# A change to a kernel

A Trainium2 kernel in raw Bass. Each change is traced through the code before it is run; then its result is given, and at the end why.

## The inputs

From the reference program:

~~~python
kernel_name = 'mk_flamingo_gated_d1_seqx_r8_f01f62'
~~~

The reference program's inputs, by name, type and shape:

~~~text
x: float32 [4, 256, 256]
fside_BxS2xS2_0: float32 [4, 256, 256]
ctx_1024: float32 [4, 256, 128]
g_xattn: float32 [1]
g_ffn: float32 [1]
L0_ffn_expert_wealth: float32 [8]
L0_ffn_conf_W: float32 [8, 256]
L0_ffn_conf_b: float32 [8]
L0_ffn_base_gate: float32 [256, 896]
L0_ffn_base_up: float32 [256, 896]
L0_ffn_base_down: float32 [896, 256]
L0_ffn_gate_A: float32 [8, 256, 64]
L0_ffn_gate_B: float32 [8, 64, 896]
L0_ffn_up_A: float32 [8, 256, 64]
L0_ffn_up_B: float32 [8, 64, 896]
L0_ffn_down_A: float32 [8, 896, 64]
L0_ffn_down_B: float32 [8, 64, 256]
~~~

## The kernel

This version passes the check below. Parts that the changes do not touch are left out, as marked.

~~~python
from contextlib import ExitStack
import concourse.bass as bass
from concourse import mybir
ALU = mybir.AluOpType
ACT = mybir.ActivationFunctionType
F32 = mybir.dt.float32
F32R = mybir.dt.float32r
I32 = mybir.dt.int32
U32 = mybir.dt.uint32
BF16 = mybir.dt.bfloat16
AX_X = mybir.AxisListType.X
P = 128
# ... lines 13 to 17 left out
GE = 2
# ... lines 19 to 21 left out
def products_of(m):
    def split_product(outs, hi, lo, whi, wlo, first, last):
        n = len(outs)
        for i in range(n):
            m.matmul(outs[i], hi, whi[i], start=first, stop=False, skip_group_check=True)
        for i in range(n):
            m.matmul(outs[i], hi, wlo[i], start=False, stop=False, skip_group_check=True)
        for i in range(n):
            ins = m.matmul(outs[i], lo, whi[i], start=False, stop=last, skip_group_check=True)
        return ins
    return split_product
def build(nc, x, fside, ctxw, g_xattn, g_ffn, wealth, conf_W, conf_b,
          base_gate, base_up, base_down, gate_A, gate_B, up_A, up_B, down_A, down_B, xn, gun, yg, out):
    NB, S, H = x.shape
    I2 = ctxw.shape[2]
    E, _, R = gate_A.shape
    I = base_gate.shape[1]
    ER = E * R
    SCALING = 16.0 / 64.0
    TB = S // P
    NT = NB * TB
    HC, EC, IC = H // P, ER // P, I // P
    IH = I // 2
    K = 2
    NG = K * NT
    PAIRS = NG * P
    G = E // GE
# ... lines 49 to 52 left out
    LATE = 2
    assert TB == 2 and HC == 2 and I2 == P and ER == 512 and IH <= 512 and fside.shape[1] == S
    stack = ExitStack()
    with stack:
        def sem(name):
            return stack.enter_context(nc.semaphore(name))
        def sb(name, shape, dt=F32, scope=stack):
            return scope.enter_context(nc.sbuf_tensor(name, shape, dt))
# ... lines 61 to 69 left out
        WdB = sb("WdB", [P, E, H], F32R)
        RING, RW = 4, 512
        raw = sb("raw", [P, RING, RW])
# ... lines 73 to 81 left out
        WB = sb("WB", [P, 2, E, I], F32R, wb_scope)
        base_scope = ExitStack()
        Wbase_hi = sb("Wbase_hi", [P, 2, HC, I], F32R, base_scope)
        Wbase_lo = sb("Wbase_lo", [P, 2, HC, I], F32R, base_scope)
        part1 = ExitStack()
        with part1:
# ... lines 88 to 135 left out
            slot = s1("slot", [P, NG, G])
# ... lines 137 to 176 left out
        with part2:
# ... lines 178 to 180 left out
            xT_hi = s2("xT_hi", [P, HC, P], F32R)
            xT_lo = s2("xT_lo", [P, HC, P], F32R)
            xa = s2("xa", [P, 2, GE, R])
# ... lines 184 to 187 left out
            gb = s2("gb", [P, I])
            hbuf = s2("hbuf", [P, I])
            hT_hi = s2("hT_hi", [P, IC, P], F32R)
            hT_lo = s2("hT_lo", [P, IC, P], F32R)
            zb = s2("zb", [P, GE, R])
# ... lines 193 to 195 left out
            nil = raw[:, 0, 0:H]
            icount = raw[:, 2:4, :].rearrange("p a w -> p (a w)")[:, 0:NT * P].bitcast(I32)
            latet = s2("latet", [P, LATE])
            onehot = s2("onehot", [P, LATE, NT * P], F32R)
        base_scope.close()
# ... lines 201 to 208 stand in the diff
            yr = sb("yr", [P, K, NT, H], F32, part3)
            y_hi = sb("y_hi", [P, LATE, H], F32R, part3)
            y_lo = sb("y_lo", [P, LATE, H], F32R, part3)
# ... lines 212 to 215 left out
        with psum:
            pG = ps("pG", [P, 2, 512], F32, psum)
            pU = ps("pU", [P, 2, 512], F32, psum)
            pT = ps("pT", [P, 2, 512], F32, psum)
            pY = ps("pY", [P, 512], F32, psum)
            pX = ps("pX", [P, 512], F32, psum)
# ... lines 222 to 225 left out
        d_raw = [sem(f"d_raw{i}") for i in range(RING)]
        s_ident, s_identb, s_tiebreak, s_expo = sem("s_ident"), sem("s_identb"), sem("s_tiebreak"), sem("s_expo")
        s_whi, s_wlo = sem("s_whi"), sem("s_wlo")
# ... lines 229 to 238 left out
        s_made, s_copied = sem("s_made"), sem("s_copied")
# ... lines 240 to 245 left out
        s_before, s_onesb, s_iota = sem("s_before"), sem("s_onesb"), sem("s_iota")
        s_before0 = sem("s_before0")
# ... lines 248 to 254 stand in the diff
        s_xT, s_xhi, s_xlo = sem("s_xT"), sem("s_xhi"), sem("s_xlo")
        s_A, s_xac, s_xaT, s_xahi, s_xalo = sem("s_A"), sem("s_xac"), sem("s_xaT"), sem("s_xahi"), sem("s_xalo")
        s_g, s_u, s_silu, s_h = sem("s_g"), sem("s_u"), sem("s_silu"), sem("s_h")
        s_hT, s_hhi, s_hlo = sem("s_hT"), sem("s_hhi"), sem("s_hlo")
        s_Wd = sem("s_Wd")
        s_down, s_zc, s_zT, s_zhi, s_zlo, s_y, s_yc = (sem("s_down"), sem("s_zc"), sem("s_zT"), sem("s_zhi"), sem("s_zlo"),
                                                       sem("s_y"), sem("s_yc"))
        d_rows = [[sem(f"d_rows{b}_{k}") for k in range(K)] for b in range(NB)]
# ... lines 263 to 267 left out
        chunks = []
        def view(n):
            return raw[:, n % RING, :]
        def add(moves, hi, lo, width):
            chunks.append((moves, hi, lo, width))
        def add_rows(source, hi, lo):
            for i in range(2):
                cols = slice(i * IH, (i + 1) * IH)
                add([(view(len(chunks))[:, 0:IH], source[:, cols])], hi[:, cols], lo[:, cols], IH)
        for gu, w in enumerate((base_gate, base_up)):
# ... lines 278 to 284 left out
        for gu, w in enumerate((gate_B, up_B)):
            for g in range(G):
                add_rows(w[GE * g:GE * (g + 1)].rearrange("e r i -> (e r) i"), WB[:, gu, GE * g, :], WB[:, gu, GE * g + 1, :])
        CH_B = len(chunks)
# ... lines 289 to 291 left out
        CH_DA = len(chunks)
# ... lines 293 to 295 left out
        CH_1 = len(chunks)
        for c0 in range(0, IC, 2):
            c1 = min(c0 + 2, IC)
            w = (c1 - c0) * H
            add([(view(len(chunks))[:, 0:w].rearrange("p (c h) -> p c h", h=H),
                  base_down[c0 * P:c1 * P, :].rearrange("(c p) h -> p c h", p=P))],
                Wd_hi[:, c0:c1, 0:H], Wd_lo[:, c0:c1, 0:H], w)
        NCH = len(chunks)
        landed = []
        for n in range(NCH):
            landed.append((landed[n - RING] if n >= RING else 0) + 16 * len(chunks[n][0]))
        PRE = NT - 2
        def results(b, k):
            g0 = (k * NT + TB * b) * P
            return yg[g0:g0 + TB * P, :].rearrange("(t p) h -> p t h", p=P)
        def late_bank(b):
            return (pG[:, 1, :], pU[:, 1, :], pT[:, 0, :], pT[:, 1, :])[b]
# ... lines 313 to 316 left out
        def is_mixed(j):
            return isinstance(j, int) and j < G
        def at(i, n=1):
# ... lines 320 to 325 stand in the diff
            return slice(0, 4) if i == 0 else slice(4, IC)
        def h_bank(i):
# ... lines 328 to 330 left out
        def _(sp):
            xv = x.rearrange("b (j p) h -> p (b j) h", p=P)
            for b in range(NB):
                sp.dma_start(xs_all[:, 2 * b:2 * b + 2, :], xv[:, 2 * b:2 * b + 2, :]).then_inc(d_x[b], 16)
            for b in range(NB):
                sp.wait_ge(d_x[b], 16)
            for n, (moves, _, _, _) in enumerate(chunks):
                if n >= RING:
# ... lines 339 to 368 stand in the diff
            sp.wait_ge(d_y, 16 * (PT - LATE))
            for b in range(NB):
                for k in range(K):
                    sp.dma_start(yr[:, k, TB * b:TB * (b + 1), :], results(b, k)).then_inc(d_rows[b][k], 16)
            ov = out.rearrange("b (j p) h -> b p j h", p=P)
            for b in range(NB):
                sp.wait_ge(s_sum, b + 1)
                sp.dma_start(ov[b], xs_all[:, TB * b:TB * (b + 1), :]).then_inc(d_out, 16)
            sp.wait_ge(d_out, 16 * NB)
        @block.gpsimd
        def _(pool):
# ... lines 380 to 402 left out
            def split_lo(n):
                _, hi, lo, width = chunks[n]
                src = raw[:, n % RING, 0:width]
                if n >= CH_DA:
                    src = src.rearrange("p (c h) -> p c h", h=H)
                pool.wait_ge(s_whi, n + 1)
                g.tensor_tensor(lo, src, hi, ALU.subtract).then_inc(s_wlo, 1)
            lo_done = [0]
            def lo(count):
                for _ in range(count):
                    split_lo(lo_done[0])
                    lo_done[0] += 1
            pool.wait_ge(s_expo, 2)
            exponents = expo[:, :].unsqueeze(1).to_broadcast([P, HC, 2])
            def rstd_of(b):
                pool.wait_ge(s_var, b + 1)
                vs = mv[:, TB * b:TB * (b + 1), 1]
                g.tensor_scalar(vs, vs, LN_EPS, None, ALU.add).then_inc(s_eps, 1)
# ... lines 421 to 428 left out
            def rstd2_of(b):
                pool.wait_ge(s_var2, b + 1)
                vs = mv2[:, TB * b:TB * (b + 1), 1]
                g.tensor_scalar(vs, vs, LN_EPS, None, ALU.add).then_inc(s_eps2, 1)
# ... lines 433 to 437 left out
            lo(1)
            roots(0)
            lo(4)
            roots(1)
            lo(1)
            roots(2)
            rstd_of(3)
            lo(5)
            roots2(0)
            roots(3)
            lo(3)
            roots2(1)
            lo(2)
            rstd2_of(0)
            lo(2)
            roots2(2)
            lo(1)
            roots2(3)
            lo(3)
            rstd2_of(1)
            lo(1)
# ... lines 459 to 465 stand in the diff
                g.indirect_dma_start(out=xin[:, :], out_offset=None, in_=xn,
                                     in_offset=bass.IndirectOffsetOnAxis(ap=tok[:, j:j + 1], axis=0)).then_inc(d_xin, 16)
            def gather_base(j):
# ... lines 469 to 475 stand in the diff
                g.indirect_dma_start(out=yg, out_offset=bass.IndirectOffsetOnAxis(ap=dest[:, j:j + 1], axis=0),
                                     in_=yb[:, :], in_offset=None).then_inc(d_y, 16)
# ... lines 478 to 482 left out
            gather(2)
            for i in range(3):
# ... lines 485 to 491 stand in the diff
                g.iota(icount[:, :], pattern=[[1, NT * P]], base=0, channel_multiplier=0).then_inc(s_prep, 1)
                g.tensor_copy(latet[:, :], tok[:, PT - LATE:PT]).then_inc(s_prep, 1)
                pool.wait_ge(s_prep, 1)
                for i in range(LATE):
                    g.indirect_dma_start(out=yg, out_offset=bass.IndirectOffsetOnAxis(ap=dest[:, PT - LATE + i:PT - LATE + i + 1], axis=0),
                                         in_=nil[:, :], in_offset=None).then_inc(d_nil, 16)
            def late_onehot(i):
                pool.wait_ge(s_prep, 3)
                g.tensor_scalar(onehot[:, i, :], icount[:, :], latet[:, i:i + 1], None, ALU.is_equal).then_inc(s_onehot, 1)
# ... lines 501 to 512 stand in the diff
                pool.wait_ge(s_out1, TB * (b + 1))
                pool.wait_ge(s_second, b + 1)
                bt = slice(TB * b, TB * (b + 1))
                g.tensor_tensor(xs_all[:, bt, :], xs_all[:, bt, :], yr[:, 1, bt, :], ALU.add).then_inc(s_both, 1)
        @block.scalar
        def _(act):
# ... lines 519 to 525 left out
            def split(count, end=CH_1):
                for _ in range(count):
                    if done[0] >= end:
                        break
                    n = done[0]
                    _, hi, _, width = chunks[n]
                    src = raw[:, n % RING, 0:width]
                    if n >= CH_DA:
                        src = src.rearrange("p (c h) -> p c h", h=H)
                    act.wait_ge(d_raw[n % RING], landed[n])
                    a.copy(hi, src).then_inc(s_whi, 1)
                    done[0] += 1
# ... lines 538 to 563 left out
            def w_row(b):
# ... lines 565 to 567 left out
                a.copy(rowb[:, 0, :], A[4 + b][:, 0:S]).then_inc(s_wrow, 1)
            def c_row(b):
# ... lines 570 to 572 left out
                a.copy(rowb[:, 1, :], A[4 + b][:, 0:S]).then_inc(s_crow, 1)
# ... lines 574 to 587 left out
            def resid(b):
                act.wait_ge(s_x2, TB * (b + 1))
                a.copy(xs_all[:, TB * b:TB * (b + 1), :].rearrange("p t h -> p (t h)"), A[b][:, :]).then_inc(s_resid, 1)
            def x2_hi(b):
                act.wait_ge(s_x2Tp, b + 1)
                a.dma_start(xn[b * S:(b + 1) * S, :].rearrange("(t p) h -> p t h", p=P), q1[:, b, 0:2, :]).then_inc(d_xn, 16)
                a.copy(x2T_hi[:, b].rearrange("p c s -> p (c s)"), A[4 + b][:, :]).then_inc(s_x2hi, 1)
            def unit_out(u):
                t, gu, i = unit_of(u)
                act.wait_ge(s_made, u + 1)
                k = u // 2
                if u == 0:
                    act.wait_ge(s_mm1, NB)
                if k >= 3 and i == 0:
                    act.wait_ge(d_bn[k % 3], 16 * (k // 3))
                a.copy(brow[:, k % 3, i * IH:(i + 1) * IH], unit_bank(u)[:, 0:IH]).then_inc(s_copied, 1)
                if i == 1:
                    act.wait_ge(s_copied, u + 1)
                    a.dma_start(gun[t * P:(t + 1) * P, gu * I:(gu + 1) * I], brow[:, k % 3, :]).then_inc(d_bn[k % 3], 16)
# ... lines 607 to 649 left out
            split(1)
# ... lines 651 to 655 left out
            unit_out(3)
            unit_out(4)
            split(1)
            c_row(3)
            split(1)
            unit_out(5)
            resid(2)
            split(2)
            x2_hi(2)
            unit_out(6)
            split(1)
            unit_out(7)
            resid(3)
            split(1)
            x2_hi(3)
# ... lines 671 to 702 stand in the diff
                    act.wait_ge(s_xaT, j)
                if is_mixed(j):
                    for e in range(GE):
                        ins = a.activation(xa[:, :, e, :], pX[:, H:2 * H].rearrange("p (a e r) -> p a e r", a=2, e=GE)[:, :, e, :],
                                           ACT.Copy, scale=mask[:, j, e:e + 1])
                else:
                    ins = a.activation(xa[:, :, :, :], pX[:, H:H + P].rearrange("p (a r) -> p a r", a=2).unsqueeze(2).to_broadcast([P, 2, GE, R]),
                                       ACT.Copy, scale=SCALING)
                ins.then_inc(s_xac, 1)
            def xa_hi(j, first=False):
                act.wait_ge(s_xaT, j + 1)
                if not first:
                    act.wait_ge(s_g, j)
                    act.wait_ge(s_u, j)
                a.copy(xaT_hi[:, :, :].rearrange("p a q -> p (a q)"), pX[:, H:H + 2 * P]).then_inc(s_xahi, 1)
            def expert(j):
                if is_mixed(j):
                    return GE * j
                return act.value_load(eid[0:1, at(j)], min_val=0, max_val=E - 1)
            def down_A_expert(j, i, e):
                if isinstance(j, int) and j == 0:
                    act.wait_ge(s_wlo, CH_DA)
                else:
                    act.wait_ge(s_down, j)
                to, w = ((Wd_hi, WdA_hi), (Wd_lo, WdA_lo))[i]
                a.copy(to[:, :, H:down_cols(j)], w[:, :, at(e, GE if is_mixed(j) else 1), :].rearrange("p c a r -> p c (a r)")).then_inc(s_Wd, 1)
            def silu(j):
                act.wait_ge(s_gadd, j)
                a.activation(gb[:, :], gb[:, :], ACT.Silu).then_inc(s_silu, 1)
            def h_hi(j, i, first=False):
# ... lines 733 to 735 left out
                a.copy(hT_hi[:, h_chunks(i), :].rearrange("p c q -> p (c q)"), h_bank(i)).then_inc(s_hhi, 1)
# ... lines 737 to 746 left out
            def z_hi(j, first=False):
                act.wait_ge(s_zT, j + 1)
                if not first:
                    act.wait_ge(s_y, j)
                a.copy(zT_hi[:, :], z_bank(j)).then_inc(s_zhi, 1)
            def y_out(j, first=False):
                act.wait_ge(s_y, j + 1)
                if not first:
                    act.wait_ge(d_y, 16 * j)
                a.copy(yb[:, :], pY[:, 0:H]).then_inc(s_yc, 1)
            def tile(j, back2=True, back3=True, last=False):
                e = expert(j - 1)
                down_A_expert(j - 1, 0, e)
                if back2:
                    z_hi(j - 2, not back3)
                if not last:
                    x_hi(j + 1)
                h_hi(j - 1, 0, not back2)
                down_A_expert(j - 1, 1, e)
                if back2:
                    y_out(j - 2, not back3)
                h_hi(j - 1, 1)
                if not last:
                    xa_out(j + 1)
                silu(j)
# ... lines 772 to 794 stand in the diff
            def late_hi(j, source):
                i = j - (PT - LATE)
                act.wait_ge(s_y, j + 1)
# ... lines 798 to 808 left out
            z_out(PT - 1, bank=pU[:, 0, 0:R])
# ... lines 810 to 814 left out
            late_hi(PT - 1, pG[:, 0, 0:H])
        @block.vector
        def _(dve):
# ... lines 818 to 844 left out
            def x_norm(b):
                dve.wait_ge(s_rstd, b + 1)
                for t in range(TB * b, TB * (b + 1)):
                    v.tensor_scalar(q1[:, b, t % TB, :], xs_all[:, t, :], mv[:, t, 0:1], rstd[:, t:t + 1],
                                    ALU.subtract, ALU.mult).then_inc(s_xn, 1)
# ... lines 850 to 905 left out
            def x1_rows(b):
# ... lines 907 to 914 left out
                v.tensor_tensor(xv_, xv_, xs_all[:, 2 * b:2 * b + 2, :], ALU.add).then_inc(s_x1, 1)
# ... lines 916 to 922 left out
            def x1_norm(b):
                dve.wait_ge(s_rstd2, b + 1)
                for t in range(TB * b, TB * (b + 1)):
                    v.tensor_scalar(q1[:, b, t % TB, :], A[b][:, t % TB * H:(t % TB + 1) * H], mv2[:, t, 0:1], rstd2[:, t:t + 1],
                                    ALU.subtract, ALU.mult).then_inc(s_x2, 1)
            def x2_lo(b):
                dve.wait_ge(s_x2hi, b + 1)
                v.tensor_tensor(x2T_lo[:, b].rearrange("p c s -> p (c s)"), A[4 + b][:, :],
                                x2T_hi[:, b].rearrange("p c s -> p (c s)"), ALU.subtract).then_inc(s_x2lo, 1)
            def cW_out():
# ... lines 933 to 935 left out
                v.tensor_tensor(cWT_lo[:, :, :], pc, cWT_hi[:, :, :], ALU.subtract).then_inc(s_cWT, 1)
# ... lines 937 to 1001 left out
            v.tensor_tensor(bids[:, :, :], A[1][:, 0:NT * E].rearrange("p (t e) -> p t e", t=NT), row(0), ALU.add).then_inc(s_logit, 1)
# ... lines 1003 to 1006 left out
            for k in range(K):
# ... lines 1008 to 1015 left out
                else:
                    v.tensor_tensor(dif[:, :], best[:, 0, :], best[:, 1, :], ALU.subtract).then_inc(s_dif, 1)
# ... lines 1018 to 1075 left out
            v.tensor_scalar(mask[:, :, 0], sorted_[:, 2, 0:G], -SCALING, SCALING, ALU.mult, ALU.add)
            link(v.scalar_tensor_tensor(out=destf[:, :], in0=sorted_[:, 0, :], scalar=float(P), in1=sorted_[:, 1, :],
                                        op0=ALU.mult, op1=ALU.add))
            link(v.tensor_tensor(sorted_[:, 3, :], sorted_[:, 3, :], fpad[:, :], ALU.mult))
            link(v.tensor_tensor(destf[:, :], destf[:, :], fpad[:, :], ALU.add))
            link(v.tensor_tensor(destf[:, :], destf[:, :], sorted_[:, 3, :], ALU.subtract))
            link(v.tensor_copy(dest[:, :], destf[:, :]))
            v.tensor_scalar(tok[:, :], dest[:, :], NT * P - 1, None, ALU.bitwise_and).then_inc(s_plan, 1)
# ... lines 1084 to 1088 left out
            for i in range(3):
                ins = v.tensor_copy(lateb[:, :, i, :], lates[:, :, :])
                if i < 2:
                    link(ins)
# ... lines 1093 to 1098 stand in the diff
            dve.wait_ge(s_share, 3)
# ... lines 1100 to 1107 stand in the diff
                                xaT_hi[:, :, :].rearrange("p a q -> p (a q)"), ALU.subtract).then_inc(s_xalo, 1)
            def halves(ap):
                return ap.rearrange("p (a i) -> p a i", a=2)
            def g_add(j, slot):
# ... lines 1112 to 1122 stand in the diff
                v.tensor_tensor(hbuf[:, :], hbuf[:, :], gb[:, :], ALU.mult).then_inc(s_h, 1)
            def h_lo(j, i):
                dve.wait_ge(s_hhi, 2 * j + i + 1)
                v.tensor_tensor(hT_lo[:, h_chunks(i), :].rearrange("p c q -> p (c q)"), h_bank(i),
                                hT_hi[:, h_chunks(i), :].rearrange("p c q -> p (c q)"), ALU.subtract).then_inc(s_hlo, 1)
            def z_lo(j):
                dve.wait_ge(s_zhi, j + 1)
                v.tensor_tensor(zT_lo[:, :], z_bank(j), zT_hi[:, :], ALU.subtract).then_inc(s_zlo, 1)
            def tile(j, slot, back2=True, last=False):
                if back2:
                    z_lo(j - 2)
                if not last:
                    x_lo(j + 1)
                h_lo(j - 1, 0)
                g_add(j, slot)
                h_lo(j - 1, 1)
                u_add(j, slot)
                if not last:
                    xa_lo(j + 1)
                h_mul(j)
            def late_lo(n):
                _, hi, lo, width = chunks[n]
# ... lines 1145 to 1165 stand in the diff
            tile(PT - 1, (PT - 1) % 2, last=True)
            def late_lo_rows(j, source):
                i = j - (PT - LATE)
                dve.wait_ge(s_yhi, i + 1)
                v.scalar_tensor_tensor(out=y_lo[:, i, :], in0=source, scalar=latew[:, i:i + 1], in1=y_hi[:, i, :],
                                       op0=ALU.mult, op1=ALU.subtract).then_inc(s_ylo, 1)
            def first_rows(b):
                dve.wait_ge(d_rows[b][0], 16)
                for t in range(TB * b, TB * (b + 1)):
                    v.scalar_tensor_tensor(out=xs_all[:, t, :], in0=yr[:, 0, t, :], scalar=share[:, 0, t:t + 1],
                                           in1=xs_all[:, t, :], op0=ALU.mult, op1=ALU.add).then_inc(s_out1, 1)
# ... lines 1177 to 1185 left out
            late_lo_rows(PT - 1, pG[:, 0, 0:H])
            for b in range(NB):
# ... lines 1188 to 1190 left out
                v.tensor_tensor(xs_all[:, bt, :], late_bank(b)[:, :].rearrange("p (t h) -> p t h", t=TB), xs_all[:, bt, :],
                                ALU.add).then_inc(s_sum, 1)
        @block.tensor
        def _(pe):
# ... lines 1195 to 1197 left out
            split_product = products_of(m)
# ... lines 1199 to 1286 left out
            def logits(b):
# ... lines 1288 to 1290 left out
                for t in range(TB * b, TB * (b + 1)):
                    q = slice((t % TB) * P, (t % TB + 1) * P)
                    for c in range(HC):
                        ins = split_product([A[1][:, t * E:(t + 1) * E]], x2T_hi[:, b, c, q], x2T_lo[:, b, c, q],
# ... lines 1295 to 1305 stand in the diff
                if u == 0:
                    pe.wait_ge(s_resid, 1)
                if u >= 2:
                    pe.wait_ge(s_copied, u - 1)
                if u % 8 == 0:
                    pe.wait_ge(s_x2lo, b + 1)
                for c in range(HC):
                    if t == 0:
                        pe.wait_ge(s_wlo, 2 * (gu * HC + c) + i + 1)
                    ins = split_product([unit_bank(u)[:, 0:IH]], x2T_hi[:, b, c, q], x2T_lo[:, b, c, q],
                                        [Wbase_hi[:, gu, c, i * IH:(i + 1) * IH]], [Wbase_lo[:, gu, c, i * IH:(i + 1) * IH]],
                                        c == 0, c == HC - 1)
                ins.then_inc(s_made, 1)
            def base(t):
                for u in range(4 * t, 4 * t + 4):
                    unit(u)
# ... lines 1322 to 1364 left out
            unit(0)
            unit(1)
            factors2(3)
            unit(2)
            q2_T(2)
            unit(3)
# ... lines 1371 to 1373 left out
            unit(4)
# ... lines 1375 to 1378 left out
            unit(5)
            logits(1)
            x2_T(2)
            unit(6)
            unit(7)
            logits(2)
            x2_T(3)
# ... lines 1386 to 1392 stand in the diff
            pe.wait_ge(s_onesb, 1)
            CNT = NG * E
            pf = pickb[:, :, :].rearrange("p g e -> p (g e)")
            m.matmul(A[7][:, 0:CNT], beforeb[:, :], pf, start=True, stop=True)
            for d in range(1, NG):
                m.matmul(A[7][:, d * E:CNT], onesb[:, :], pf[:, 0:CNT - d * E], start=False, stop=True, skip_group_check=True)
# ... lines 1399 to 1405 stand in the diff
            for g in range(NG):
# ... lines 1407 to 1413 stand in the diff
            for g in range(NG):
                ins = m.matmul(A[6][:, 256:256 + 3 * LATE], atrow[:, g, :], lateb[:, g].rearrange("p a i -> p (a i)"),
                               start=(g == 0), stop=(g == NG - 1))
            ins.then_inc(s_latep, 1)
            def expert(j):
                if is_mixed(j):
                    return GE * j
                return pe.value_load(eid[0:1, at(j)], min_val=0, max_val=E - 1)
            def x_T(j):
                pe.wait_ge(d_xin, 16 * (j + 1))
                if not (isinstance(j, int) and j == 0):
                    pe.wait_ge(s_xalo, j)
                for c in range(HC):
                    ins = m.transpose(pX[:, c * P:(c + 1) * P], xin[:, c * P:(c + 1) * P], ident[:, :])
                ins.then_inc(s_xT, 1)
            def project_A(j, e):
# ... lines 1430 to 1439 stand in the diff
                for gu in range(2):
                    ins = m.transpose(pX[:, H + gu * P:H + (gu + 1) * P], xa[:, gu].rearrange("p e r -> p (e r)"), ident[:, :])
                ins.then_inc(s_xaT, 1)
            def expand_B(j, gu, i, e, first=False):
                if i == 0:
# ... lines 1445 to 1460 stand in the diff
                    ins = m.matmul(to, x_lo, wsl, start=False, stop=True, skip_group_check=True)
                if i == 1:
                    ins.then_inc((s_g, s_u)[gu], 1)
            def h_T(j, i, first=False):
                if i == 0:
                    pe.wait_ge(s_h, j + 1)
                if not first:
                    pe.wait_ge(s_hlo, 2 * j - 1 + i)
                for c in range(IC)[h_chunks(i)]:
                    ins = m.transpose(pT[:, i, (c % 4) * P:(c % 4 + 1) * P], hbuf[:, c * P:(c + 1) * P], ident[:, :])
                ins.then_inc(s_hT, 1)
            def down_products(j, chunks_, first=False):
                if chunks_[0] == 0:
                    pe.wait_ge(s_Wd, 2 * (j + 1))
                    if first:
                        pe.wait_ge(s_wlo2, NCH - CH_1)
# ... lines 1477 to 1487 left out
            def z_T(j):
                pe.wait_ge(s_zc, j + 1)
                own = isinstance(j, int) and j == PT - 1
                m.matmul(z_bank(j), zb[:, :, :].rearrange("p e r -> p (e r)"), ident[:, :], start=own, stop=own,
                         is_transpose=True, skip_group_check=True).then_inc(s_zT, 1)
            def last_down_A(e):
                pe.wait_ge(s_uadd, PT - 1)
                pe.wait_ge(s_hhi, 2 * PT)
                wsl = [w[:, :, at(e), :].rearrange("p c a r -> p c (a r)") for w in (WdA_hi, WdA_lo)]
                for i in range(2):
                    for c in range(IC):
                        m.matmul(pU[:, 0, 0:R], hT_hi[:, c, :], wsl[i][:, c, :], start=(i == 0 and c == 0), stop=False,
                                 skip_group_check=True)
                pe.wait_ge(s_hlo, 2 * PT)
                for c in range(IC):
                    ins = m.matmul(pU[:, 0, 0:R], hT_lo[:, c, :], wsl[0][:, c, :], start=False, stop=(c == IC - 1),
                                   skip_group_check=True)
                ins.then_inc(s_down, 1)
            def last_down(chunks_):
                pe.wait_ge(s_gadd, PT - 1)
                for c in chunks_:
                    split_product([pG[:, 0, 0:H]], hT_hi[:, c, :], hT_lo[:, c, :],
                                  [Wd_hi[:, c, 0:H]], [Wd_lo[:, c, 0:H]], c == 0, c == IC - 1)
# ... lines 1511 to 1517 stand in the diff
                    wsl = WdB[:, at(e), :].rearrange("p a w -> p (a w)")
                    m.matmul(to, zT_hi[:, :], wsl, start=False, stop=False, skip_group_check=True)
                    ins = m.matmul(to, zT_lo[:, :], wsl, start=False, stop=True, skip_group_check=True)
# ... lines 1521 to 1541 stand in the diff
                if not last:
# ... lines 1543 to 1566 stand in the diff
            with pe.Fori(G + 4, PT - 2, 2) as j:
                tile(j)
                tile(j + 1)
            tile(PT - 1, last=True)
# ... lines 1571 to 1573 left out
            down_B_products(PT - 2, expert(PT - 2))
            last_down_A(expert(PT - 1))
# ... lines 1576 to 1578 left out
            down_B_products(PT - 1, expert(PT - 1), pG[:, 0, 0:H])
            pe.wait_ge(s_onehot, LATE)
            for i in range(LATE):
                pe.wait_ge(s_ylo, i + 1)
                for b in range(NB):
                    for y in (y_hi, y_lo):
                        for t in range(TB):
                            q = (TB * b + t) * P
                            ins = m.matmul(late_bank(b)[:, t * H:(t + 1) * H], onehot[:, i, q:q + P], y[:, i, :],
# ... lines 1588 to 1607 left out
    for name, rows, cols in (("normed", tokens, shape[2]), ("base_products", tokens, 2 * inputs['L0_ffn_base_gate'].shape[1]),
                             ("results", pairs + 128 * tiles, shape[2])):
# ... lines 1610 to 1614 left out
~~~

## The check

Each version is built for the chip and then run in the instruction-level simulator with its race detector on. The run must end, and the outputs must be finite and agree with the reference within bounds. A version can fail by a data race, a semaphore race, a deadlock, NaN or inf, wrong values, a read of memory that it has not written, or a refusal by the build. The simulator fills memory that was never written with NaN and refuses most reads of bytes that still belong to an earlier tile.

## Change 1, to the kernel above

~~~diff
--- before.py
+++ after.py
@@ -201,8 +201,7 @@
         bin_scope = ExitStack()
         with bin_scope:
             bin_ = sb("bin", [P, 2, 2, I], F32, bin_scope)
-            turn_B = sb("turn_B", [P, 2, I], F32, bin_scope)
-            turn_dB = sb("turn_dB", [P, G, H], F32, bin_scope)
+            held_B = sb("held_B", [P, 2, 2, I], F32R, bin_scope)
         wb_scope.close()
         part3 = ExitStack()
         with part3:
@@ -248,7 +247,7 @@
         s_pickb, s_rank, s_atrow, s_attrib, s_sorted, s_plan = (sem("s_pickb"), sem("s_rank"), sem("s_atrow"), sem("s_attrib"),
                                                                sem("s_sorted"), sem("s_plan"))
         d_xin, d_y = sem("d_xin"), sem("d_y")
-        d_lower, d_turned = sem("d_lower"), sem("d_turned")
+        s_held, s_crossed, s_turned = sem("s_held"), sem("s_crossed"), sem("s_turned")
         d_bin = [sem("d_bin0"), sem("d_bin1")]
         s_gadd, s_uadd = sem("s_gadd"), sem("s_uadd")
         s_direct = sem("s_direct")
@@ -320,6 +319,13 @@
             return slice(i, i + n) if isinstance(i, int) else bass.ds(i, n)
         def down_cols(j):
             return H + (GR if is_mixed(j) else R)
+        def pair_B(g, a):
+            return WB[:, :, GE * g + a, :]
+        def pair_dB(a):
+            return WdB[:, a:E:GE, :]
+        held_dB = onehot[:, 0, 0:G * H].rearrange("p (g h) -> p g h", g=G)
+        x0_hi, x0_lo = hT_lo[:, 0:HC, :], hT_lo[:, HC:2 * HC, :]
+        CH_P = CH_B + 4
         def z_bank(j):
             return pX[:, 0:P] if isinstance(j, int) and j == PT - 1 else pY[:, H + GR:H + GR + P]
         def h_chunks(i):
@@ -339,30 +345,6 @@
                     sp.wait_ge(s_wlo, min(n - RING + 1, CH_1))
                 for dst, src in moves:
                     sp.dma_start(dst, src).then_inc(d_raw[n % RING], 16)
-            def lower_out(to, w):
-                sp.dma_start(to[0:R], w(0)[R:P]).then_inc(d_lower, 16)
-                sp.dma_start(to[R:P], w(1)[0:R]).then_inc(d_lower, 16)
-            def crossed_in(w, held):
-                sp.dma_start(w(0)[R:P], held[R:P]).then_inc(d_turned, 16)
-                sp.dma_start(w(1)[0:R], held[0:R]).then_inc(d_turned, 16)
-            def pair_B(g):
-                return lambda a: WB[:, :, GE * g + a, :].bitcast(F32)
-            def pair_dB(a):
-                return WdB[:, a:E:GE, :].bitcast(F32)
-            sp.wait_ge(s_wlo, CH_1)
-            sp.wait_ge(s_direct, 1)
-            lower_out(turn_dB, pair_dB)
-            for g in range(G):
-                if g:
-                    sp.wait_ge(d_turned, 32 * g)
-                lower_out(turn_B, pair_B(g))
-                sp.wait_ge(d_lower, 32 * (g + 2))
-                sp.wait_ge(s_g, g + 1)
-                sp.wait_ge(s_u, g + 1)
-                crossed_in(pair_B(g), turn_B)
-            sp.wait_ge(d_turned, 32 * G)
-            sp.wait_ge(s_y, G)
-            crossed_in(pair_dB, turn_dB)
             sp.wait_ge(s_u, PT)
             sp.wait_ge(s_g, PT)
             sp.wait_ge(d_nil, 16 * LATE)
@@ -459,7 +441,7 @@
             rstd2_of(2)
             lo(3)
             rstd2_of(3)
-            lo(11)
+            lo(CH_P - lo_done[0])
             def gather(j):
                 if j:
                     pool.wait_ge(s_xT, j)
@@ -469,7 +451,7 @@
                 if j >= 3:
                     pool.wait_ge(s_gadd, j - 2)
                     pool.wait_ge(s_uadd, j - 2)
-                g.indirect_dma_start(out=bin_[:, j % 2].rearrange("p a i -> p (a i)"), out_offset=None, in_=gun,
+                g.indirect_dma_start(out=bin_[:, (j + 1) % 2].rearrange("p a i -> p (a i)"), out_offset=None, in_=gun,
                                      in_offset=bass.IndirectOffsetOnAxis(ap=tok[:, j:j + 1], axis=0)).then_inc(d_bin[j % 2], 16)
             def scatter(j):
                 pool.wait_ge(s_yc, j + 1)
@@ -485,7 +467,13 @@
                 pool.wait_ge(d_bn[i], 16 * len(range(i, 2 * NT, 3)))
             pool.wait_ge(s_direct, 1)
             gather_base(1)
+            pool.wait_ge(s_direct, 2)
             gather_base(2)
+            def hold_B(g):
+                if g >= 2:
+                    pool.wait_ge(s_turned, g - 1)
+                nc.gpsimd.tensor_copy(held_B[:, g % 2], pair_B(g, 0)).then_inc(s_held, 1)
+            hold_B(0)
             def late_rows():
                 pool.wait_ge(s_wlo2, NCH - CH_1)
                 g.memset(nil[:, :], 0.0).then_inc(s_prep, 1)
@@ -501,12 +489,17 @@
             for j in range(3, PT + 4 - LATE):
                 if j < PT:
                     gather(j)
+                if j - 2 < G:
+                    hold_B(j - 2)
                 if j >= 4:
                     scatter(j - 4)
                 if j < PT:
                     gather_base(j)
-                if j == 6:
+                if j == G + 2:
+                    g.tensor_copy(held_dB, pair_dB(0)).then_inc(s_held, 1)
                     late_rows()
+                if j == 8:
+                    pool.wait_ge(s_turned, G + 1)
                 if 8 <= j < 8 + LATE:
                     late_onehot(j - 8)
             for b in range(NB):
@@ -671,32 +664,29 @@
             split(1)
             unit_out(8)
             unit_out(9)
-            split(2)
+            split(1)
             act.wait_ge(s_logit, 1)
             a.activation(bids[:, :, :], bids[:, :, :], ACT.Sigmoid).then_inc(s_sig, 1)
+            split(1)
             for u in range(10, 13):
                 unit_out(u)
-            for u in range(13, 18):
+            for u in range(13, 17):
                 unit_out(u)
                 split(1)
             act.wait_ge(s_dif, 1)
             a.activation(share[:, 0, :], dif[:, :], ACT.Sigmoid).then_inc(s_share, 1)
             a.activation(share[:, 1, :], dif[:, :], ACT.Sigmoid, scale=-1.0).then_inc(s_share, 1)
-            for u in range(18, 21):
-                unit_out(u)
-                split(1)
-            for u in range(21, 4 * NT - 1):
+            for u in range(17, 27):
                 unit_out(u)
             act.wait_ge(s_plan, 1)
             act.wait_ge(d_xn, 16 * NB)
             act.wait_ge(s_share, 3)
             def x_hi(j):
                 act.wait_ge(s_xT, j + 1)
-                if not (isinstance(j, int) and j == 0):
+                first = isinstance(j, int) and j == 0
+                if not first:
                     act.wait_ge(s_A, j)
-                if isinstance(j, int) and j == 1:
-                    act.wait_ge(s_direct, 1)
-                a.copy(xT_hi[:, :, :].rearrange("p c q -> p (c q)"), pX[:, 0:H]).then_inc(s_xhi, 1)
+                a.copy((x0_hi if first else xT_hi[:, :, :]).rearrange("p c q -> p (c q)"), pX[:, 0:H]).then_inc(s_xhi, 1)
             def xa_out(j):
                 act.wait_ge(s_A, j + 1)
                 if not (isinstance(j, int) and j == 0):
@@ -772,23 +762,40 @@
                 if not last:
                     xa_hi(j + 1)
                 z_out(j - 1, not back2)
+            def cross_B(g):
+                act.wait_ge(s_held, g + 1)
+                act.wait_ge(s_g, g + 1)
+                act.wait_ge(s_u, g + 1)
+                a.copy(pair_B(g, 0)[R:P], pair_B(g, 1)[0:R]).then_inc(s_crossed, 1)
             x_hi(0)
+            unit_out(27)
+            xa_out(0)
+            unit_out(28)
+            split(1)
+            xa_hi(0, first=True)
+            unit_out(29)
+            unit_out(30)
+            x_hi(1)
             unit_out(4 * NT - 1)
-            xa_out(0)
-            xa_hi(0, first=True)
+            xa_out(1)
+            split(NCH - CH_1, NCH)
+            xa_hi(1)
             a.activation(warm[:, :], gates[:, 0:1], ACT.Silu).then_inc(s_warm, 1)
-            x_hi(1)
             for i in range(3):
                 act.wait_ge(d_bn[i], 16 * len(range(i, 2 * NT, 3)))
-            act.wait_ge(s_g, 1)
+            act.wait_ge(s_direct, 1)
             a.activation(gb[:, :].rearrange("p (a i) -> p a i", a=2), pG[:, :, 0:IH], ACT.Silu).then_inc(s_silu, 1)
-            xa_out(1)
-            xa_hi(1)
-            split(NCH - CH_1, NCH)
             tile(1, back2=False)
-            tile(2, back3=False)
-            for j in range(3, G + 2):
-                tile(j)
+            cross_B(0)
+            for j in range(2, G + 2):
+                tile(j, back3=(j > 2))
+                if j < G:
+                    cross_B(j - 1)
+                if j == G - 1:
+                    cross_B(j)
+            act.wait_ge(s_held, G + 1)
+            act.wait_ge(s_y, G)
+            a.copy(pair_dB(0)[R:P], pair_dB(1)[0:R]).then_inc(s_crossed, 1)
             with act.Fori(G + 2, PT - 1) as j:
                 tile(j)
             tile(PT - 1, last=True)
@@ -1093,6 +1100,16 @@
                     link(v.tensor_tensor(lates[:, :, :], lates[:, :, :], lateb[:, :, i, :], ALU.subtract))
                 else:
                     ins.then_inc(s_lateb, 1)
+            def split_lo(n):
+                _, hi, lo, width = chunks[n]
+                src = raw[:, n % RING, 0:width]
+                if n >= CH_DA:
+                    src = src.rearrange("p (c h) -> p c h", h=H)
+                dve.wait_ge(s_whi, n + 1)
+                dve.wait_ge(s_wlo, n)
+                v.tensor_tensor(lo, src, hi, ALU.subtract).then_inc(s_wlo, 1)
+            for n in range(CH_P, CH_1 - 1):
+                split_lo(n)
             dve.wait_ge(s_latep, 1)
             v.tensor_reduce(latew[:, :], A[6][:, 256:256 + 3 * LATE].rearrange("p (a i) -> p i a", a=3), AX_X, ALU.add).then_inc(s_latew, 1)
             dve.wait_ge(s_plan, 1)
@@ -1100,8 +1117,10 @@
             dve.wait_ge(d_xn, 16 * NB)
             def x_lo(j):
                 dve.wait_ge(s_xhi, j + 1)
-                v.tensor_tensor(xT_lo[:, :, :].rearrange("p c q -> p (c q)"), pX[:, 0:H],
-                                xT_hi[:, :, :].rearrange("p c q -> p (c q)"), ALU.subtract).then_inc(s_xlo, 1)
+                first = isinstance(j, int) and j == 0
+                x_hi, x_lo_ = (x0_hi, x0_lo) if first else (xT_hi[:, :, :], xT_lo[:, :, :])
+                v.tensor_tensor(x_lo_.rearrange("p c q -> p (c q)"), pX[:, 0:H], x_hi.rearrange("p c q -> p (c q)"),
+                                ALU.subtract).then_inc(s_xlo, 1)
             def xa_lo(j):
                 dve.wait_ge(s_xahi, j + 1)
                 v.tensor_tensor(xaT_lo[:, :, :].rearrange("p a q -> p (a q)"), pX[:, H:H + 2 * P],
@@ -1112,11 +1131,11 @@
                 dve.wait_ge(s_g, j + 1)
                 dve.wait_ge(d_bin[slot], 8 * j + (0, 8)[slot])
                 dve.wait_ge(s_h, j)
-                v.tensor_tensor(halves(gb[:, :]), pG[:, :, 0:IH], halves(bin_[:, slot, 0, :]), ALU.add).then_inc(s_gadd, 1)
+                v.tensor_tensor(halves(gb[:, :]), pG[:, :, 0:IH], halves(bin_[:, 1 - slot, 0, :]), ALU.add).then_inc(s_gadd, 1)
             def u_add(j, slot):
                 dve.wait_ge(s_u, j + 1)
                 dve.wait_ge(s_hT, 2 * j)
-                v.tensor_tensor(halves(hbuf[:, :]), pU[:, :, 0:IH], halves(bin_[:, slot, 1, :]), ALU.add).then_inc(s_uadd, 1)
+                v.tensor_tensor(halves(hbuf[:, :]), pU[:, :, 0:IH], halves(bin_[:, 1 - slot, 1, :]), ALU.add).then_inc(s_uadd, 1)
             def h_mul(j):
                 dve.wait_ge(s_silu, j + 1)
                 dve.wait_ge(s_uadd, j)
@@ -1145,21 +1164,29 @@
                 dve.wait_ge(s_whi, n + 1)
                 v.tensor_tensor(lo, raw[:, n % RING, 0:width].rearrange("p (c h) -> p c h", h=H), hi, ALU.subtract).then_inc(s_wlo2, 1)
             dve.wait_ge(s_resid, NB)
+            def turn_B(g):
+                dve.wait_ge(s_crossed, g + 1)
+                v.tensor_copy(pair_B(g, 1)[0:R], held_B[R:P, g % 2]).then_inc(s_turned, 1)
             x_lo(0)
             xa_lo(0)
+            split_lo(CH_1 - 1)
             x_lo(1)
+            for n in range(CH_1, NCH):
+                late_lo(n)
+            xa_lo(1)
             for i in range(3):
                 dve.wait_ge(d_bn[i], 16 * len(range(i, 2 * NT, 3)))
-            dve.wait_ge(s_u, 1)
+            dve.wait_ge(s_direct, 2)
             dve.wait_ge(s_silu, 1)
             v.tensor_tensor(halves(hbuf[:, :]), pU[:, :, 0:IH], halves(gb[:, :]), ALU.mult).then_inc(s_h, 1)
-            xa_lo(1)
-            for n in range(CH_1, NCH):
-                late_lo(n)
-            tile(1, 1, back2=False)
-            tile(2, 0)
-            for j in range(3, G + 2):
-                tile(j, j % 2)
+            for j in range(1, G + 2):
+                tile(j, j % 2, back2=(j > 1))
+                if j < G:
+                    turn_B(j - 1)
+                if j == G - 1:
+                    turn_B(j)
+            dve.wait_ge(s_crossed, G + 1)
+            v.tensor_copy(pair_dB(1)[0:R], held_dB[R:P]).then_inc(s_turned, 1)
             with dve.Fori(G + 2, PT - 2, 2) as j:
                 tile(j, 0)
                 tile(j + 1, 1)
@@ -1295,11 +1322,12 @@
                                             [cWT_hi[:, c, :]], [cWT_lo[:, c, :]], c == 0, c == HC - 1)
                 if b == NB - 1:
                     ins.then_inc(s_conf, 1)
-            def base_product(gu, c, x_hi, x_lo, last):
-                pp = (pG, pU)[gu]
-                return split_product([pp[:, i, 0:IH] for i in range(2)], x_hi, x_lo,
-                                     [Wbase_hi[:, gu, c, i * IH:(i + 1) * IH] for i in range(2)],
-                                     [Wbase_lo[:, gu, c, i * IH:(i + 1) * IH] for i in range(2)], c == 0, last)
+            def direct(gu):
+                for c in range(HC):
+                    ins = split_product([(pG, pU)[gu][:, i, 0:IH] for i in range(2)], x0_hi[:, c, :], x0_lo[:, c, :],
+                                        [Wbase_hi[:, gu, c, i * IH:(i + 1) * IH] for i in range(2)],
+                                        [Wbase_lo[:, gu, c, i * IH:(i + 1) * IH] for i in range(2)], False, c == HC - 1)
+                ins.then_inc(s_direct, 1)
             def unit(u):
                 t, gu, i = unit_of(u)
                 b, q = t // TB, slice((t % TB) * P, (t % TB + 1) * P)
@@ -1386,7 +1414,7 @@
             unit(8)
             unit(9)
             logits(3)
-            for u in range(10, 18):
+            for u in range(10, 14):
                 unit(u)
             pe.wait_ge(s_pickb, 1)
             pe.wait_ge(s_before, 2)
@@ -1399,7 +1427,7 @@
             for g in range(NG):
                 ins = m.matmul(A[7][:, CNT:CNT + E], onesb[:, :], pickb[:, g, :], start=False, stop=(g == NG - 1), skip_group_check=True)
             ins.then_inc(s_rank, 1)
-            for u in range(18, 24):
+            for u in range(14, 21):
                 unit(u)
             pe.wait_ge(s_atrow, 1)
             pe.wait_ge(s_attrib, 1)
@@ -1407,7 +1435,7 @@
                 ins = m.matmul(A[6][:, 0:4 * PT], atrow[:, g, :], attrib[:, g].rearrange("p a j -> p (a j)"),
                                start=(g == 0), stop=(g == NG - 1))
             ins.then_inc(s_sorted, 1)
-            for u in range(24, 4 * NT - 1):
+            for u in range(21, 27):
                 unit(u)
             pe.wait_ge(s_plan, 1)
             pe.wait_ge(s_lateb, 1)
@@ -1430,10 +1458,11 @@
                 pe.wait_ge(s_xlo, j + 1)
                 n = GE if is_mixed(j) else 1
                 to = pX[:, H:H + n * P].rearrange("p (a r) -> p a r", a=2)
+                x_hi, x_lo = (x0_hi, x0_lo) if isinstance(j, int) and j == 0 else (xT_hi, xT_lo)
                 for c in range(HC):
                     wsl = [w[:, c].rearrange("p a g (b r) -> p a (g b) r", b=GE)[:, :, at(e, n), :].rearrange("p a b r -> p a (b r)")
                            for w in (WA_hi, WA_lo)]
-                    ins = split_product([to], xT_hi[:, c, :], xT_lo[:, c, :], [wsl[0]], [wsl[1]], c == 0, c == HC - 1)
+                    ins = split_product([to], x_hi[:, c, :], x_lo[:, c, :], [wsl[0]], [wsl[1]], c == 0, c == HC - 1)
                 ins.then_inc(s_A, 1)
             def xa_T(j):
                 pe.wait_ge(s_xac, j + 1)
@@ -1445,16 +1474,17 @@
                     pe.wait_ge(s_xalo, j + 1)
                     if first:
                         pe.wait_ge(s_wlo, CH_B)
+                        pe.wait_ge(s_copied, 4 * NT - 1)
                     elif isinstance(j, int) and j == 1:
                         pe.wait_ge((s_silu, s_h)[gu], 1)
                     else:
                         pe.wait_ge((s_gadd, s_uadd)[gu], j - 1)
                     if isinstance(j, int) and j == G:
-                        pe.wait_ge(d_turned, 32 * G)
+                        pe.wait_ge(s_turned, G)
                 to, cols = (pG, pU)[gu][:, i, 0:IH], slice(i * IH, (i + 1) * IH)
                 x_hi, x_lo = xaT_hi[:, gu, :], xaT_lo[:, gu, :]
                 if is_mixed(j):
-                    ins = split_product([to], x_hi, x_lo, [WB[:, gu, e, cols]], [WB[:, gu, e + 1, cols]], not first, True)
+                    ins = split_product([to], x_hi, x_lo, [WB[:, gu, e, cols]], [WB[:, gu, e + 1, cols]], True, not first)
                 else:
                     wsl = WB[:, gu, at(e), cols].rearrange("p a w -> p (a w)")
                     m.matmul(to, x_hi, wsl, start=True, stop=False, skip_group_check=True)
@@ -1511,7 +1541,7 @@
             def down_B_products(j, e, to=pY[:, 0:H]):
                 pe.wait_ge(s_zlo, j + 1)
                 if isinstance(j, int) and j == G:
-                    pe.wait_ge(d_turned, 32 * (G + 1))
+                    pe.wait_ge(s_turned, G + 1)
                 if is_mixed(j):
                     ins = split_product([to], zT_hi[:, :], zT_lo[:, :], [WdB[:, e, :]], [WdB[:, e + 1, :]], False, True)
                 else:
@@ -1521,21 +1551,22 @@
                 ins.then_inc(s_y, 1)
             def tile(j, back2=True, last=False):
                 e = expert(j)
+                gate_first = last or not back2
                 expand_B(j, 0, 0, e)
                 if not last:
                     x_T(j + 1)
                 if back2:
                     z_T(j - 2)
+                if gate_first:
+                    expand_B(j, 0, 1, e)
                 h_T(j - 1, 0, not back2)
-                if last:
-                    expand_B(j, 0, 1, e)
                 expand_B(j, 1, 0, e)
-                if not last:
+                if not gate_first:
                     expand_B(j, 1, 1, e)
                 h_T(j - 1, 1, not back2)
                 if back2:
                     down_B_products(j - 2, expert(j - 2))
-                expand_B(j, 1 if last else 0, 1, e)
+                expand_B(j, 1 if gate_first else 0, 1, e)
                 if not last:
                     project_A(j + 1, expert(j + 1))
                 down_products(j - 1, range(0, 3), not back2)
@@ -1543,24 +1574,23 @@
                     xa_T(j + 1)
                 down_products(j - 1, range(3, IC), not back2)
             x_T(0)
-            unit(4 * NT - 1)
+            unit(27)
             pe.wait_ge(s_wlo, CH_A)
             project_A(0, expert(0))
-            for c in range(HC):
-                base_product(1, c, xT_hi[:, c, :], xT_lo[:, c, :], False)
+            unit(28)
             xa_T(0)
+            unit(29)
+            unit(30)
+            x_T(1)
+            unit(4 * NT - 1)
+            project_A(1, expert(1))
+            for gu in range(2):
+                for i in range(2):
+                    expand_B(0, gu, i, expert(0), True)
+            xa_T(1)
             pe.wait_ge(s_copied, 4 * NT)
-            for c in range(HC):
-                ins = base_product(0, c, xT_hi[:, c, :], xT_lo[:, c, :], False)
-            ins.then_inc(s_direct, 1)
-            x_T(1)
-            e = expert(0)
-            expand_B(0, 0, 0, e, True)
-            expand_B(0, 0, 1, e, True)
-            project_A(1, expert(1))
-            expand_B(0, 1, 0, e, True)
-            expand_B(0, 1, 1, e, True)
-            xa_T(1)
+            direct(0)
+            direct(1)
             tile(1, back2=False)
             for j in range(2, G + 4):
                 tile(j)
~~~

### Trace

1. Inventory, in diff order.
   - `turn_B` and `turn_dB` become `held_B` [P,2,2,I].
   - `d_lower` and `d_turned` become `s_held`, `s_crossed` and `s_turned`.
   - New views: `pair_B`, `pair_dB`, `held_dB` (on `onehot`), `x0_hi`/`x0_lo` (on `hT_lo`), and `CH_P`.
   - SP loses the turning DMAs.
   - Pool stops its splits at `CH_P`, writes `bin_` slot (j+1)%2, and gains `hold_B` and the `held_dB` copy.
   - Act has new split counts, the start order 27..31, `cross_B`, and late splits moved earlier.
   - DVE gains `split_lo`, `turn_B` and swapped `bin_` reads.
   - PE moves units, makes `direct` follow `expand_B(0)`, and reorders `tile(1)`.

2. Sizes. `pX[:, H:2H]` viewed as a=2, e=2, r gives R=64 with H=256, so E=8, G=4, NT=8, and there are 32 units. `held_dB` takes G*H=1024 columns of `onehot`, whose row is NT*P=1024, so it fits. `h_chunks` and `range(3, IC)` need IC of at least 4, so `hT_lo[:, 2:4]` exists. `held_B` is 16I bytes, the size of `Wbase_lo`.

3. Does `bin_`/`held_B` overwrite live base weights? If the new tensors take the closed base area in order, `bin_[:,0]` lies on `Wbase_hi` gu 0 and `bin_[:,1]` on gu 1. `gather_base(1)` writes slot 0 after `s_direct` 1, when `direct(0)` is done. `gather_base(2)` writes slot 1 after `s_direct` 2, and both holds also follow 2. DVE at j=1 has slot 1, waits `d_bin[1]` at 16, and reads `1 - slot` = 0. The pairing is consistent.

4. Is the swap algebraically right? Before it, WB[e0] is [hi e0; hi e1] and WB[e1] is [lo e0; lo e1]. `cross_B` puts WB[e1][0:64] into WB[e0][64:128]. `turn_B` puts the held hi e1 into WB[e1][0:64]. The result is [hi e0; lo e0] and [hi e1 in 0:64; lo e1], the layout the removed DMAs made. Each copy has one SBUF input and starts at partition 0 or 64. The Trainium skill's Vector hang rule concerns two SBUF inputs in different quadrants, and these have one.

5. Ordering of the swap. `hold_B(g)` → `s_held` g+1 → act, which also waits `s_g` and `s_u` at g+1, so PE has finished with those weights → `s_crossed` → DVE → `s_turned`. Buffer reuse: `hold_B(2)` waits `s_turned` 1 and `hold_B(3)` waits 2, one per reused slot. No access is left unordered.

6. Deadlock around PE `tile(4)`, which waits `s_turned` 4? DVE runs `turn_B(2)` and `turn_B(3)` after its `tile(3)`. Act runs `cross_B(3)` after its `tile(3)`, needing `s_g` 4 (PE `tile(3)`) and `s_held` 4. Pool's `hold_B(3)` is at j=5, behind `gather(5)`, which needs `s_xT` 5, i.e. `x_T(4)` in PE `tile(3)`, and `s_turned` 2 from DVE after `tile(2)`. Pool j=4 needs `s_yc` 1 (act `tile(2)`) and `s_gadd` 2. Nothing asks for PE `tile(4)`; the cycle does not exist.

7. The down weights. Pool copies `held_dB` at j=6, after `gather_base(6)`, which needs `s_gadd` 4. Act's cross follows `tile(5)` and waits `s_held` 5 and `s_y` 4. DVE turns at `s_crossed` 5, and PE `down_B_products(4)` in `tile(6)` waits `s_turned` 5. Everything act's and DVE's `tile(5)` need comes from PE `tile(5)`. `late_onehot(0)` overwrites `held_dB` only past `s_turned` 5 at j=8. Ordered.

8. Splits. The printed pool counts sum to 26 before `lo(11)`, so CH_1 reads as 37. With CH_P=32, DVE takes 32 to 35 and later 36. Two engines now increment `s_wlo`: DVE waits `s_wlo` ≥ n before each, so the increments are serial. Chunk 36 shares ring slot 0 with 32 and loads at `s_wlo` 33, which needs DVE's first split, itself after `lateb`. Act must therefore have split exactly 36 chunks before `x_hi(0)`: 35 would starve DVE, and 37 tried ahead of the later units could block. Act's earlier split calls are partly left out, so the total cannot be formed. The delayed `split(1)` after `unit_out(28)` matches DVE's `split_lo(CH_1 - 1)` after `xa_lo(0)`.

9. Start sequence. `project_A(0)` needs `s_xlo` 1 from DVE. `xa_T(0)` needs `xa_out(0)`, which act issues after `unit_out(27)`. `unit(29)` needs `s_copied` 28 and `unit(30)` needs 29, the latter from `unit_out(28)`. `x_T(1)` needs `s_xalo` 1: act `xa_hi(0)`, then DVE. `unit(31)` needs 30, `unit_out(29)`. `expand_B(0)` needs 31, `unit_out(30)`, ahead of `x_hi(1)`. `project_A(1)` needs `s_xlo` 2, behind `split_lo(36)`, whose `s_whi` precedes `xa_hi(0)`. The order runs through.

10. PSUM accumulation. `expand_B(0)` now passes start True on the first product of each of four banks, and `direct` passes False throughout. By the Trainium skill's PSUM page the first clears the bank's bits and the rest accumulate, so the sum is whole. Act reads `pG` after `s_direct` 1 and DVE reads `pU` after 2. PE's `expand_B(1,0)` waits `s_silu` 1 and `expand_B(1,1)` waits `s_h` 1. Does unit 31's bank collide with `expand_B(0)`, which asks only for 31 copies? `unit_bank` is left out. Unit 0 waits for the first residual, which points to `A[0]` for even units, and unit 30 is covered by the wait on 31. The odd bank cannot be settled here.

11. `tile(1)` with `gate_first`: all of `expand_B(1,0,·)` moves before `h_T(0)`, and `s_g` 2 comes earlier. Every (gu, i) is still issued once; in other tiles the order is the former one.

12. Is `x0` safe in `hT_lo`? It is read last by `direct(1)`. DVE's `h_lo(0,0)` waits `s_hhi` 1, behind `h_T(0)`, which PE issues after `direct(1)` and which itself needs `s_h` 1, hence `s_direct` 2. The later side closes. On the early side, `x_hi(0)` writes there while units 27 to 31 still read `x2T` and `brow` drains. The addresses of those earlier tensors are left out. The same applies to the late splits into `Wd_hi`, now before act's `d_bn` waits.

13. Weighing. The riskiest printed new access is `turn_B` over weights PE has read, closed by `s_crossed` behind `s_g` and `s_u`. The printed chains close. What remains is the odd unit bank, aliasing with part-one tensors (a race) and the hidden split count (a deadlock), none shown to fail. The forecast is a pass with moderate confidence.

Verdict before the run: it passes the check (chance of passing: 66 in 100).

### Result

The version passed the check. It also gave the right result on a Trainium2 chip.

## Why change 1 passed

A near version failed with a data race:

~~~text
RaceCondition: Serialization hazard (Pool instruction with Q7 core 4 reading SBUF partitions 64-79 then Pool instruction with Q7 core 0 reading SBUF partitions 64-79): the earlier instruction completes at semaphore $200 >= 48 and engine Pool has only waited for $200 >= 32 when the current instruction issues; two Q7 cores both reading, or both writing, the same 16 SBUF partitions at the same time can corrupt data and hang the Pool engine (seen on trn2 hardware). Make the Pool engine wait for the earlier instruction's completion before it issues the current one.
Earlier instruction:
[cut]
~~~

From that version to this one:

~~~diff
--- before.py
+++ after.py
@@ -324,5 +324,5 @@
         def pair_dB(a):
             return WdB[:, a:E:GE, :]
-        held_dB = onehot[R:P, 0, 0:G * H].rearrange("p (g h) -> p g h", g=G)
+        held_dB = onehot[:, 0, 0:G * H].rearrange("p (g h) -> p g h", g=G)
         x0_hi, x0_lo = hT_lo[:, 0:HC, :], hT_lo[:, HC:2 * HC, :]
         CH_P = CH_B + 4
@@ -473,5 +473,5 @@
                 if g >= 2:
                     pool.wait_ge(s_turned, g - 1)
-                nc.gpsimd.tensor_copy(held_B[R:P, g % 2], pair_B(g, 0)[R:P]).then_inc(s_held, 1)
+                nc.gpsimd.tensor_copy(held_B[:, g % 2], pair_B(g, 0)).then_inc(s_held, 1)
             hold_B(0)
             def late_rows():
@@ -497,5 +497,5 @@
                     gather_base(j)
                 if j == G + 2:
-                    g.tensor_copy(held_dB, pair_dB(0)[R:P]).then_inc(s_held, 1)
+                    g.tensor_copy(held_dB, pair_dB(0)).then_inc(s_held, 1)
                     late_rows()
                 if j == 8:
@@ -1187,5 +1187,5 @@
                     turn_B(j)
             dve.wait_ge(s_crossed, G + 1)
-            v.tensor_copy(pair_dB(1)[0:R], held_dB).then_inc(s_turned, 1)
+            v.tensor_copy(pair_dB(1)[0:R], held_dB[R:P]).then_inc(s_turned, 1)
             with dve.Fori(G + 2, PT - 2, 2) as j:
                 tile(j, 0)
~~~

Most exposed are the new Pool copies. The swap needs only the upper half, and `turn_B` reads `held_B[R:P, g % 2]`. This version still writes `tensor_copy(held_B[:, g % 2], pair_B(g, 0))` over all 128 partitions.

The near version copied `[R:P]` alone. By the settled rule, Pool cores count from the operand's start partition. A start of 64 gives core 0 partitions 64-79, which core 4 serves in an operand that starts at 0. The message names exactly that pair, core 4 then core 0, both reading 64-79. Its rule is that Pool must wait for the earlier instruction's completion, and Pool had waited for 32 where 48 was needed. The GPSIMD page agrees that consecutive Pool instructions are no barrier between cores.

The later access is likely a `hold_B` copy. The earlier is likely an indirect gather, since 48 is three increments of 16, but its text is cut. Full-width operands keep core 4 on 64-79 in both. `held_dB` was widened likewise, and DVE now slices `held_dB[R:P]`.

The data stays ordered. `hold_B` raises `s_held`, `cross_B` also waits `s_g` and `s_u`, and `turn_B` waits `s_crossed`. Reuse of a held slot waits `s_turned`, and PE at j = G waits `s_turned` too.

The trace in hindsight. The outcome was right, but the decisive Pool core map was never examined. Step 5 closed only the semaphore chain, whose order is correct, and step 4 checked start partitions only for the Vector hang rule.

Step 7 is false at "Everything act's and DVE's `tile(5)` need comes from PE `tile(5)`". DVE's `g_add(5)` also waits `d_bin` for `gather_base(5)`, and act's `y_out(3)` waits `d_y` 48 from `scatter(2)`. Pool issues both before the `held_dB` copy, so no cycle forms.

Step 11 is false at "in other tiles the order is the former one". With `last`, `expand_B(j, 0, 1, e)` now precedes `h_T(j - 1, 0, ...)`.

CH_P=32, the split total, the odd unit bank and the early aliasing rested on left-out lines. The pass shows no fault from them in this run.

To carry over. When a Pool compute copy is added beside other Pool instructions, check each operand's start partition, because a start of 64 gives core 0 the partitions that core 4 serves from start 0.
